# A change to a kernel

A Trainium2 kernel in raw Bass. Each change is traced through the code before it is run; then its result is given, and at the end why.

## The inputs

From the reference program:

~~~python
kernel_name = 'mk_flamingo_gated_d4_seqx_r4_63bc36'
~~~

The reference program's inputs, by name, type and shape:

~~~text
x: float32 [4, 1024, 256]
ctx_1024: float32 [4, 77, 256]
mask_BxSxS2_ik1: int32 [4, 1024, 77]
g_xattn: float32 [4]
g_ffn: float32 [4]
L0_xattn_Wq: float32 [256, 256]
L0_xattn_bq: float32 [256]
L0_xattn_Wk: float32 [256, 256]
L0_xattn_bk: float32 [256]
L0_xattn_Wv: float32 [256, 256]
L0_xattn_bv: float32 [256]
L0_xattn_Wo: float32 [256, 256]
L0_xattn_bo: float32 [256]
L0_ffn_prototypes: float32 [32, 256]
L0_ffn_B: float32 [32, 16, 256]
L0_ffn_A: float32 [32, 256, 16]
L0_ffn_bias: float32 [32, 256]
L0_ffn_temp: float32 []
L1_xattn_w_kv: float32 [256, 2048]
L1_xattn_w_q: float32 [256, 1024]
L1_xattn_w_out1: float32 [1024, 256]
L1_xattn_w_out2: float32 [256, 256]
L1_xattn_gamma: float32 [256]
L1_ffn_w_gate: float32 [1024, 256]
L1_ffn_w_up: float32 [1024, 256]
L1_ffn_w_down: float32 [256, 1024]
L2_xattn_Wk1: float32 [16, 256, 16]
L2_xattn_Wv1: float32 [16, 256, 16]
L2_xattn_Wq1: float32 [16, 256, 16]
L2_xattn_Wo1: float32 [256, 256]
L2_xattn_bo1: float32 [256]
L2_xattn_Wk2: float32 [16, 256, 16]
L2_xattn_Wv2: float32 [16, 256, 16]
L2_xattn_Wq2: float32 [16, 256, 16]
L2_xattn_Wo2: float32 [256, 256]
L2_xattn_bo2: float32 [256]
L2_xattn_Wf: float32 [256, 256]
L2_xattn_bf: float32 [256]
L2_xattn_g1: float32 [256]
L2_xattn_b1: float32 [256]
L2_xattn_g2: float32 [256]
L2_xattn_b2: float32 [256]
L2_xattn_g3: float32 [256]
L2_xattn_b3: float32 [256]
L2_ffn_router_indices: int32 [512, 2]
L2_ffn_routing_weights: float32 [512, 8]
L2_ffn_gate_up_proj: float32 [8, 256, 512]
L2_ffn_gate_up_proj_bias: float32 [8, 512]
L2_ffn_down_proj: float32 [8, 256, 256]
L2_ffn_down_proj_bias: float32 [8, 256]
L3_xattn_Wq: float32 [256, 256]
L3_xattn_bq: float32 [256]
L3_xattn_Wk: float32 [256, 256]
L3_xattn_bk: float32 [256]
L3_xattn_Wv: float32 [256, 256]
L3_xattn_bv: float32 [256]
L3_ffn_gate_kernel: float32 [256, 8]
L3_ffn_w0_kernel: float32 [8, 256, 512]
L3_ffn_w1_kernel: float32 [8, 256, 512]
L3_ffn_wo_kernel: float32 [8, 512, 256]
~~~

## The kernel

This version passes the check below. Parts that the changes do not touch are left out, as marked.

~~~python
from contextlib import ExitStack
import concourse.bass as bass
from concourse import mybir
import numpy as np
P = 128
D = 256
KD = D // P
B, S = 4, 1024
T = B * S // P
TB = S // P
CH = 4
CT = CH * P
NC = 77
H = 16
# ... lines 15 to 46 left out
        self.sem, self.base, self.k = sem, start, 0
    def enter(self, base):
        self.base, self.k = base, 0
# ... lines 50 to 81 left out
def load_stage(chip, dram):
    nc = chip.nc
    with ExitStack() as ctx:
# ... lines 85 to 103 left out
        def _(pool):
# ... lines 105 to 109 left out
            nc.gpsimd.affine_select(out=chip.ident[:], in_=chip.ident[:], compare_op=ALU.not_equal, fill=1.0,
                                    base=0, pattern=[[-1, P]], channel_multiplier=1)
# ... lines 112 to 117 left out
def fold_stage(chip, dram):
# ... lines 119 to 122 left out
    with ExitStack() as ctx:
        def sb(name, shape, dt=F32):
            return ctx.enter_context(nc.sbuf_tensor(f"L1_{name}", shape, dt))
# ... lines 126 to 135 left out
        rs, nm, nb = sb("rs", [P, 2, CH]), sb("nm", [P, 2, CH]), sb("nb", [P, 2, CH])
# ... lines 137 to 147 left out
        stats_done, rstd_done, xn_done = sem("stats_done"), sem("rstd_done"), sem("xn_done")
        ring_full, ring_free = sem("ring_full"), sem("ring_free")
        s_full, shifted, exp_done, inv_done, p_done = sem("s_full"), sem("shifted"), sem("exp_done"), sem("inv_done"), sem("p_done")
        t_full, t_free = sem("t_full"), sem("t_free")
        stats2_done, rstd2_done, norm2_done, x_done = sem("stats2_done"), sem("rstd2_done"), sem("norm2_done"), sem("x_done")
        dve_step, pool_step = sem("dve_step"), sem("pool_step")
# ... lines 154 to 189 left out
        def _(pe):
# ... lines 191 to 201 left out
            def project(kind, name):
                for m in range(HH):
                    o = pre(kind, m)
                    for k in range(KD):
                        mm = nc.tensor.matmul(o[:, 0:B * NC], w[name][:, k, m * P:(m + 1) * P], chip.ctxT[:, k, :], start=(k == 0), stop=(k == KD - 1))
                    mm.then_inc(filled_pre, 1)
# ... lines 208 to 385 left out
        def _(dve):
# ... lines 387 to 412 left out
            def unit(U):
                dve.wait_ge(s_full, U + 1)
                s = S_ps[U % 2][:, :, 0:BK].rearrange("p a (h k) -> p a h k", k=NC)
                m = mx[:, U % 2, :].rearrange("p (a h) -> p a h", a=2)
                link(nc.vector.tensor_reduce(m, s, AX.X, ALU.max))
                if U >= PBUF:
                    dve.wait_ge(t_full, U - PBUF + 1)
                nc.vector.tensor_tensor(prob[:, U % PBUF, :].rearrange("p (a h k) -> p a h k", a=2, k=NC), s,
                                        wide(m.unsqueeze(3), [P, 2, 4, NC]), ALU.subtract).then_inc(shifted, 1)
# ... lines 422 to 486 left out
def attend_stage(chip, dram, kind):
# ... lines 488 to 491 left out
    masked = normed = kind == "L0"
    G, UNITS = T // CH, 2 * T
    BIG = -1e30
    with ExitStack() as ctx:
        def sb(name, shape, dt=F32):
            return ctx.enter_context(nc.sbuf_tensor(f"{kind}_{name}", shape, dt))
# ... lines 498 to 510 left out
        if normed:
            stat, mv, rs, ve = sb("stat", [P, 2, CH, 6]), sb("mv", [P, 2, CH, 2]), sb("rs", [P, 2, CH]), sb("ve", [P, 2, CH])
            nm, nb = sb("nm", [P, 2, CH]), sb("nb", [P, 2, CH])
            gvec = sb("gvec", [P, D])
        if masked:
            mask_i, maskb, identb = sb("mask_i", [P, TB, NC], I32), sb("maskb", [P, 2, TB, NC], BF16), sb("identb", [P, P], BF16)
# ... lines 517 to 519 left out
        stats_done, rstd_done, xn_done = sem("stats_done"), sem("rstd_done"), sem("xn_done")
        ring_full, ring_free = sem("ring_full"), sem("ring_free")
        s_full, shifted, exp_done, inv_done, p_done = sem("s_full"), sem("shifted"), sem("exp_done"), sem("inv_done"), sem("p_done")
        t_full, t_free = sem("t_full"), sem("t_free")
        x_done, stored = sem("x_done"), sem("stored")
        dve_step, pool_step = sem("dve_step"), sem("pool_step")
# ... lines 526 to 579 left out
        def _(pe):
# ... lines 581 to 587 left out
            def project():
                for m in range(2):
                    o = bank(FILL["k", m])
                    for k in range(KD):
                        mm = nc.tensor.matmul(o[:, 0:B * NC], w[f"{kind}_Wk"][:, k, m * P:(m + 1) * P], chip.ctxT[:, k, :],
                                              start=(k == 0), stop=(k == KD - 1))
                    mm.then_inc(ring_full, 1)
# ... lines 595 to 692 left out
        def _(act):
# ... lines 694 to 697 left out
            def project():
                for m in range(2):
                    o = filled(FILL["k", m])
                    if masked:
                        nc.scalar.activation(kT[:, m, :], o[:, 0:B * NC], ACT.Identity, bias=chip.col("L0_xattn_bk")[:, m:m + 1]).then_inc(ring_free, 1)
                    else:
                        nc.scalar.activation(kT[:, m, :], o[:, 0:B * NC], ACT.Copy).then_inc(ring_free, 1)
# ... lines 705 to 740 left out
            def normalise(g, i):
# ... lines 742 to 746 left out
                nc.scalar.activation(xn[:, i, :], chip.x[:, (CH * g + i) * D:(CH * g + i + 1) * D], ACT.Identity, bias=nb[:, j, i:i + 1],
                                     scale=rs[:, j, i:i + 1]).then_inc(xn_done, 1)
# ... lines 749 to 783 left out
        def _(dve):
# ... lines 785 to 788 left out
            def stats(g, half):
# ... lines 790 to 792 left out
                if half:
# ... lines 794 to 797 left out
                    ins.then_inc(stats_done, 1)
# ... lines 799 to 805 left out
            def masks(b):
                dve.wait_ge(mask_in, 16 * (b + 1))
                nc.vector.tensor_scalar(maskb[:, b % 2], mask_i[:], 0.0, BIG, ALU.is_equal, ALU.mult).then_inc(masks_done, 1)
            def unit(U):
                dve.wait_ge(s_full, U + 1)
                s = S_ps[U % 2][:, :, 0:BK].rearrange("p a (h k) -> p a h k", k=NC)
                m = mx[:, U % 2, :].rearrange("p (a h) -> p a h", a=2)
                link(nc.vector.tensor_reduce(m, s, AX.X, ALU.max))
                if U >= PBUF:
                    dve.wait_ge(t_full, U - PBUF + 1)
                nc.vector.tensor_tensor(prob[:, U % PBUF, :].rearrange("p (a h k) -> p a h k", a=2, k=NC), s,
                                        wide(m.unsqueeze(3), [P, 2, 4, NC]), ALU.subtract).then_inc(shifted, 1)
            def total(U):
                dve.wait_ge(exp_done, U + 1)
# ... lines 820 to 848 left out
        def _(pool):
            step = Count(pool_step)
            def link(ins):
                ins.then_inc(pool_step, 1)
                pool.wait_ge(pool_step, step.up())
            def rstd(g):
                j = g % 2
                pool.wait_ge(stats_done, g + 1)
# ... lines 857 to 860 left out
                nc.gpsimd.tensor_tensor(nb[:, j, :], nm[:, j, :], rs[:, j, :], ALU.mult).then_inc(rstd_done, 1)
# ... lines 862 to 880 left out
            if masked:
                nc.gpsimd.tensor_copy(identb[:], chip.ident[:]).then_inc(identb_done, 1)
# ... lines 883 to 941 left out
def experts_stage(chip, dram):
# ... lines 943 to 946 left out
    with ExitStack() as ctx:
        def sb(name, shape, dt=F32):
            return ctx.enter_context(nc.sbuf_tensor(f"L0F_{name}", shape, dt))
# ... lines 950 to 975 left out
        def _(pe):
# ... lines 977 to 982 left out
            def turn_x(t, p):
                pe.wait_ge(s["xn_done"], t + 1)
# ... lines 985 to 988 left out
            def project(t, p):
                pe.wait_ge(s["xT_free"], t + 2)
                pe.wait_ge(s["d_free"], t + 1)
                for k in range(KD):
                    mm = nc.tensor.matmul(d_ps[:, 0:NE], xT[:, p, k, :], w["L0F_protoT"][:, k, :], start=(k == 0), stop=(k == KD - 1))
                mm.then_inc(s["d_full"], 1)
                pe.wait_ge(s["hg_done"], t + 1)
                for k in range(KD):
                    mm = nc.tensor.matmul(h_ps[p][:], xT[:, p, k, :], w["L0F_BT"][:, k, :], start=(k == 0), stop=(k == KD - 1))
                mm.then_inc(s["h_full"], 1)
# ... lines 999 to 1016 left out
        def _(act):
            for n in ("xT_free", "d_free", "hT_free", "gT_free", "o_free"):
                act.sem_inc(s[n], 1)
            def copy_x(t, p):
                act.wait_ge(s["xn_done"], t + 1)
# ... lines 1022 to 1044 left out
        def _(dve):
# ... lines 1046 to 1058 left out
            def stats(t, p):
# ... lines 1060 to 1062 left out
                nc.vector.bn_aggr(mv[:, p, :], stat[:, p, :]).then_inc(s["stats_done"], 1)
                link.leave()
            def normalise(t, p):
                dve.wait_ge(s["rstd_done"], t + 1)
                nc.vector.tensor_scalar(xn[:, p, :], tile_of(chip, t), mv[:, p, 0:1], rs[:, p:p + 1],
                                        ALU.subtract, ALU.mult).then_inc(s["xn_done"], 1)
# ... lines 1069 to 1095 left out
        def _(pool):
# ... lines 1097 to 1100 left out
            def rstd(t, p):
                link.enter(0, t)
                pool.wait_ge(s["stats_done"], t + 1)
                chip.settle(pool)
                link(nc.gpsimd.tensor_scalar(ve[:, p:p + 1], mv[:, p, 1:2], 1e-5, None, ALU.add))
                nc.gpsimd.tensor_tensor(rs[:, p:p + 1], ve[:, p:p + 1], chip.neghalf[:, 0:1], ALU.pow).then_inc(s["rstd_done"], 1)
# ... lines 1107 to 1131 left out
def ternary_stage(chip, dram):
# ... lines 1133 to 1137 left out
    with ExitStack() as ctx:
        def sb(name, shape, dt=F32):
            return ctx.enter_context(nc.sbuf_tensor(f"L1F_{name}", shape, dt))
# ... lines 1141 to 1147 left out
        identb = sb("identb", [P, P], BF16)
# ... lines 1149 to 1244 left out
        def _(dve):
# ... lines 1246 to 1263 left out
            def stats(t, q):
# ... lines 1265 to 1268 left out
                nc.vector.bn_aggr(mv[:, p, :], stat[:, p, :]).then_inc(s["stats_done"], 1)
                link.leave()
            def normalise(t, q):
                p = q % 2
                link.enter(1, t)
                dve.wait_ge(s["rstd_done"], t + 1)
                link(nc.vector.tensor_scalar(xn[:, p, :], tile_of(chip, t), mv[:, p, 0:1], rs[:, p:p + 1], ALU.subtract, ALU.mult))
                nc.vector.tensor_reduce(am[:, p:p + 1], xn[:, p, :], AX.X, ALU.max, apply_absolute_value=True).then_inc(s["xn_done"], 1)
# ... lines 1277 to 1302 left out
        def _(pool):
# ... lines 1304 to 1311 left out
            def rstd(t, q):
                p = q % 2
                link.enter(0, t)
                pool.wait_ge(s["stats_done"], t + 1)
                chip.settle(pool)
                link(nc.gpsimd.tensor_scalar(ve[:, p:p + 1], mv[:, p, 1:2], 1e-5, None, ALU.add))
                nc.gpsimd.tensor_tensor(rs[:, p:p + 1], ve[:, p:p + 1], chip.neghalf[:, 0:1], ALU.pow).then_inc(s["rstd_done"], 1)
                link.leave()
            def scale_x(t, q):
                p = q % 2
                link.enter(1, t)
                pool.wait_ge(s["xn_done"], t + 1)
# ... lines 1324 to 1347 left out
def routed_stage(chip, dram):
    nc = chip.nc
    E, F, SEQ = 8, 256, 512
# ... lines 1351 to 1353 left out
    with ExitStack() as ctx:
        def sb(name, shape, dt=F32):
            return ctx.enter_context(nc.sbuf_tensor(f"L2F_{name}", shape, dt))
# ... lines 1357 to 1387 left out
        def _(pe):
            pe.sem_inc(s["gu_full"], 2)
            for i in range(NT):
                pe.wait_ge(s["xn_done"], i + 1)
# ... lines 1392 to 1446 left out
        def _(dve):
# ... lines 1448 to 1454 left out
            ins.then_inc(s["stats_done"], 1)
# ... lines 1456 to 1464 left out
            dve.wait_ge(s["rstd_done"], 1)
            for i in range(NT):
                nc.vector.tensor_scalar(xn[:, i, :], chip.x[:, i * D:(i + 1) * D], mv[:, i, 0:1], rs[:, i:i + 1],
                                        ALU.subtract, ALU.mult).then_inc(s["xn_done"], 1)
# ... lines 1469 to 1498 left out
        def _(pool):
            pool.wait_ge(s["stats_done"], 1)
            nc.gpsimd.tensor_scalar(ve[:], mv[:, :, 1], 1e-5, None, ALU.add).then_inc(s["pool_step"], 1)
            pool.wait_ge(s["pool_step"], 1)
            nc.gpsimd.tensor_tensor(rs[:], ve[:], chip.neghalf[:, 0:NT], ALU.pow).then_inc(s["rstd_done"], 1)
# ... lines 1504 to 1506 left out
def front_stage(chip, dram, a):
    nc, w = chip.nc, chip.w
    G, E = T // CH, 8
# ... lines 1510 to 1512 left out
    with ExitStack() as ctx:
        def sb(name, shape, dt=F32):
            return ctx.enter_context(nc.sbuf_tensor(f"L3_{name}", shape, dt))
# ... lines 1516 to 1526 left out
        pT = free[0:NC, used:used + 2 * CT].rearrange("p (j t) -> p j t", j=2)
# ... lines 1528 to 1532 left out
        rs, nm, nb = sb("rs", [P, 2, 2, CH]), sb("nm", [P, 2, CH]), sb("nb", [P, 2, CH])
        pre_full, pre_copied, v_done = sem("pre_full"), sem("pre_copied"), sem("v_done")
        stats1_done, rstd1_ve, rstd1_rs, xn1_done = sem("stats1_done"), sem("rstd1_ve"), sem("rstd1_rs"), sem("xn1_done")
        stats2_done, rstd2_ve, rstd2_rs, rstd2_done, xn2_done = sem("stats2_done"), sem("rstd2_ve"), sem("rstd2_rs"), sem("rstd2_done"), sem("xn2_done")
        t_full, t_copied, s_full, max_done, exp_done = sem("t_full"), sem("t_copied"), sem("s_full"), sem("max_done"), sem("exp_done")
# ... lines 1538 to 1574 left out
        def _(pe):
# ... lines 1576 to 1578 left out
            for m in range(KD):
# ... lines 1580 to 1582 left out
                mm.then_inc(pre_full, 1)
            for half in range(2):
# ... lines 1585 to 1589 left out
                mm.then_inc(pre_full, 1)
            pe.wait_ge(pre_copied, 2)
            for m in range(KD):
                for k in range(KD):
                    mm = nc.tensor.matmul(o_ps[m][:, 0:B * NC], w["L3_WqT"][:, k, m * P:(m + 1) * P], kT[:, k, :], start=(k == 0), stop=(k == KD - 1))
                mm.then_inc(pre_full, 1)
            for k in range(KD):
                mm = nc.tensor.matmul(pT_ps[0:1, 0:B * NC], chip.col("L3_xattn_bq")[:, k:k + 1], kT[:, k, :], start=(k == 0), stop=(k == KD - 1))
            mm.then_inc(pre_full, 1)
            pe.wait_ge(v_done, B)
            def scores(g):
                b = g // 2
                pe.wait_ge(t_copied, TURN[1, g, KD - 1] + 1)
                if g >= 1:
                    pe.wait_ge(exp_done, g)
# ... lines 1605 to 1613 left out
            def turn(which, g, k):
# ... lines 1615 to 1621 left out
                mm.then_inc(t_full, 1)
            def turn_p(g):
                pe.wait_ge(exp_done, g + 1)
# ... lines 1625 to 1663 left out
        def _(act):
            for m in range(KD):
                act.wait_ge(pre_full, m + 1)
                nc.scalar.activation(kT[:, m, :], o_ps[m][:, 0:B * NC], ACT.Identity, bias=chip.col("L3_xattn_bk")[:, m:m + 1]).then_inc(pre_copied, 1)
            for m in range(KD):
                act.wait_ge(pre_full, 5 + m)
                nc.scalar.activation(fold[:, m, :], o_ps[m][:, 0:B * NC], ACT.Copy).then_inc(pre_copied, 1)
            act.wait_ge(pre_full, 7)
            nc.scalar.activation(fbias[:].rearrange("p b n -> p (b n)"), pT_ps[0:1, 0:B * NC], ACT.Copy).then_inc(pre_copied, 1)
            def exp(g):
# ... lines 1674 to 1679 left out
                ins.then_inc(exp_done, 1)
            def copy_x(which, g, k):
                u = TURN[which, g, k]
                act.wait_ge(t_full, u + 1)
# ... lines 1684 to 1687 left out
            def copy_p(g):
# ... lines 1689 to 1691 left out
                nc.scalar.activation(pT[:, g % 2, :], pT_ps[0:NC, :], ACT.Copy).then_inc(p_copied, 1)
            def normalise(g):
                act.wait_ge(rstd2_done, g + 1)
                if g >= 2:
                    act.wait_ge(t_full, TURN[2, g - 2, KD - 1] + 1)
                    act.wait_ge(xn_out[g % 2], 16 * (g // 2))
                for n in range(CH):
                    nc.scalar.activation(xn2[:, g % 2, n, :], tile(g, n), ACT.Identity, scale=rs[:, 1, g % 2, n:n + 1],
                                         bias=nb[:, g % 2, n:n + 1]).then_inc(xn2_done, 1)
# ... lines 1701 to 1715 left out
        def _(dve):
# ... lines 1717 to 1739 left out
            def add(g):
                dve.wait_ge(exp_done, g + 1)
# ... lines 1742 to 1747 left out
            for i in range(-2, G + 1):
# ... lines 1749 to 1755 left out
                if i == -2:
                    for half in range(2):
                        dve.wait_ge(pre_full, 3 + half)
# ... lines 1759 to 1762 left out
        def _(pool):
# ... lines 1764 to 1777 left out
            def normalise(g):
                rstd(0, g)
                if g >= 2:
                    pool.wait_ge(t_full, TURN[1, g - 2, KD - 1] + 1)
                    chip.settle(pool)
                for n in range(CH):
                    nc.gpsimd.tensor_scalar(xn1[:, g % 2, n, :], tile(g, n), mv[:, 0, g % 2, n, 0:1], rs[:, 0, g % 2, n:n + 1],
                                            ALU.subtract, ALU.mult).then_inc(xn1_done, 1)
            def bias(g):
                rstd(1, g)
                nc.gpsimd.tensor_tensor(nb[:, g % 2, :], nm[:, g % 2, :], rs[:, 1, g % 2, :], ALU.mult).then_inc(rstd2_done, 1)
# ... lines 1789 to 1795 left out
def self_stage(chip, dram):
    nc, w = chip.nc, chip.w
    BIG = -1e30
    SK = 1.0 / 32.0
    HD = D // H
    KR = 6 * HD
    MR = KR + 2
    QUADS = H // 4
# ... lines 1804 to 1809 stand in the diff
    TURN_AT = 9
    with ExitStack() as ctx:
        def sb(name, shape, dt=F32):
            return ctx.enter_context(nc.sbuf_tensor(f"L2S_{name}", shape, dt))
        def ps(name, shape, dt=F32):
            return ctx.enter_context(nc.psum_tensor(f"L2S_{name}", shape, dt))
        s_ps = [ps(f"s_ps{i}", [P, S]) for i in range(2)]
        t_ps = [ps(f"t_ps{i}", [P, 512]) for i in range(2)]
# ... lines 1818 to 1820 left out
        xn = sb("xn", [P, TB, D])
        xT = sb("xT", [P, KD, S])
        part = sb("part", [P, 2, 3, S], BF16)
        q6 = sb("q6", [MR, 2, 4, S], BF16)
        k6 = sb("k6", [MR, 2, 4, S], BF16)
        v = sb("v", [P, TB, H * VC + 32 - VC])
        pT = sb("pT", [P, 2, 4, 512])
        attT = pT[:, 0, :, :].rearrange("p j t -> p (j t)").rearrange("p (k t) -> p k t", k=KD)
# ... lines 1829 to 1841 stand in the diff
        s["mrow_in"] = chip.queued["mrow_in"]
        block = ctx.enter_context(nc.Block())
        R_USES = 3 * QUADS
        def uses_of_r(more):
            order = []
            for q in range(QUADS):
                order += ([("o", q - 1, 1)] if q else []) + [("o", q, 0)]
                order += [("m", q + 1)] if q + 1 < QUADS or more else []
            order += [("o", QUADS - 1, 1)]
            return {use: n + 1 for n, use in enumerate(order)}
        def nothing(*a):
            pass
        def self_walk(more, peak=nothing, turn_max=nothing, unit=nothing, values=nothing, copy_out=nothing,
                      turn_out=nothing, norm=nothing, turn_x=nothing, project=nothing, make_v=nothing, finish=nothing):
            for q in range(QUADS):
                pending = list(range(NP)) if q + 1 < QUADS or more else []
                for st in range(NS):
                    share = pending[:SHARE[q > 0][st]]
                    pending = pending[SHARE[q > 0][st]:]
                    for j in range(4):
                        unit(q, st, j)
                        for n in share[j:j + 1]:
                            peak(q + 1, n)
                    for n in share[4:]:
                        peak(q + 1, n)
                    before = (q, st - 1) if st else (q - 1, NS - 1)
                    if before[0] >= 0:
                        values(*before)
                        if before[1] in (TB // 2 - 1, NS - 1):
                            copy_out(before[0], STEPS[before[1]][0])
                    if st == TB // 2 + 1:
                        turn_out(q, 0)
                    if st == 1 and q:
                        turn_out(q - 1, 1)
                    if st == TURN_AT and (q + 1 < QUADS or more):
                        turn_max(q + 1)
                    if (q, st) == (1, 8):
                        norm()
                    if more:
                        if (q, st) == (1, 10):
                            turn_x()
                        if (q, st) == (1, 11):
                            project(0)
                        if (q, st) == (2, 10):
                            project(1)
            values(QUADS - 1, NS - 1)
            copy_out(QUADS - 1, 1)
            turn_out(QUADS - 1, 1)
            if more:
                make_v()
            finish()
        def before_all(norm=nothing, turn_x=nothing, project=nothing, make_v=nothing, peak=nothing, turn_max=nothing):
            norm()
            turn_x()
            project(0)
            project(1)
            make_v()
            for n in range(NP):
                peak(0, n)
            turn_max(0)
        def low(st):
            c, kt = STEPS[st]
            return max(0, (kt - 4 * c) * P)
        FILLS, COPIES = lambda b: 8 + 12 * b, lambda b: 8 + 10 * b
        @block.sync
        def _(sp):
# ... lines 1908 to 1917 left out
            def batch(b, more):
                nb = 0 if b is None else b + 1
                def write(f):
                    which, m = f % 2, f // 2
                    sp.wait_ge(s["split_done"], 4 * nb + f + 2)
                    chip.settle(sp)
                    for p in range(3):
                        for qq in range(2):
                            at = p if which == 0 else 2 - p
                            sp.dma_start(dram["parts"][bass.ds(nb * 2 + which, 1), 2 * m + qq, at, :, :, :].rearrange("o d h s -> (o d h) s"),
                                         part[64 * qq:64 * qq + 64, f % 2, p, :]).then_inc(s[f"written{which}"], 16)
                def written(batch, half):
                    for which in range(2):
                        sp.wait_ge(s[f"written{which}"], (2 * batch + 1 + half) * 96)
# ... lines 1932 to 1943 left out
                for q in range(2, QUADS + 2 if more else QUADS):
                    done = b * QUADS * NS * 4 + (q - 2) * NS * 4
                    of, own = (b, q) if q < QUADS else (b + 1, q - QUADS)
                    if q == 2:
                        written(b, 1)
                    sp.wait_ge(s["t_full"], done + 4 * (TB // 2))
                    chip.settle(sp)
                    if q == QUADS:
                        written(b + 1, 0)
                    load(of, own, "q", lowc, s[f"loaded_low{q % 2}"])
                    sp.wait_ge(s["t_full"], done + 4 * TB)
                    chip.settle(sp)
                    load(of, own, "k", lowc, s[f"loaded_low{q % 2}"])
                    sp.wait_ge(s["t_full"], done + 4 * NS)
                    chip.settle(sp)
                    load(of, own, "q", highc, s[f"loaded_high{q % 2}"])
                    load(of, own, "k", highc, s[f"loaded_high{q % 2}"])
                    if more and q in (3, QUADS):
# ... lines 1962 to 1967 left out
                chip.settle(sp)
                sp.sem_inc(s["att_free"], 1)
            batch(None, True)
            with sp.Fori(0, B - 1) as b:
                batch(b, True)
            batch(B - 1, False)
        @block.tensor
        def _(pe):
# ... lines 1976 to 1982 stand in the diff
                fills, copies, rests = (0, 0, 0) if b is None else (FILLS(b), COPIES(b), 4 * b + 4)
                R_AT = uses_of_r(more)
                rbase = 0 if b is None else 1 + R_USES * b
                if b is None:
                    R_AT = {("m", 0): 1}
                b0 = 0 if b is None else b
                def turn_x():
                    nb = 0 if b is None else b + 1
                    if b is not None:
                        pe.wait_ge(s["mx_done"], NP * (QUADS * b + 3) + 2)
                    pe.wait_ge(s["xn_done"], TB * nb + TB)
                    for dh in range(KD):
                        for i in range(TB):
                            mm = nc.tensor.transpose(s_ps[dh][:, i * P:(i + 1) * P], xn[:, i, dh * P:(dh + 1) * P], chip.ident[:])
                        mm.then_inc(s["pre_full"], 1)
                def project(m):
                    if m == 0:
                        pe.wait_ge(s["act_pre"], copies + 2)
                    elif b is not None:
                        pe.wait_ge(s["mx_done"], NP * (QUADS * b + 4) + 2)
                    else:
                        pe.wait_ge(s["rest_done"], rests + 2)
                    for f in range(2):
                        for c in range(2):
                            for k in range(KD):
                                mm = nc.tensor.matmul(s_ps[f][:, c * 512:(c + 1) * 512], w[("L2S_Wq", "L2S_Wk")[f]][:, k, m * P:(m + 1) * P],
                                                      xT[:, k, c * 512:(c + 1) * 512], start=(k == 0), stop=(k == KD - 1))
                        mm.then_inc(s["pre_full"], 1)
                def make_v():
                    if b is None:
                        pe.wait_ge(s["rest_done"], rests + 4)
                    else:
                        pe.wait_ge(s["mx_done"], NP * (QUADS * b + 5) + 2)
                    for half in range(2):
# ... lines 2017 to 2021 left out
                        mm.then_inc(s["pre_full"], 1)
                def peak(q, n):
                    i, hs = PEAKS[n]
                    number = NP * (QUADS * b0 + q) + n
                    if n == 0:
                        pe.wait_ge(s[f"loaded_low{q % 2}"], 96 * (2 * b0 + q // 2 + 1))
                        if q == 0:
                            pe.wait_ge(s["act_pre"], 8)
                        if q == 1:
                            pe.wait_ge(s["y_done"], 2 * b0 + 1)
                            pe.wait_ge(s["act_pre"], copies)
                        if q == 3 and more:
                            pe.wait_ge(s["rest_done"], rests + 2)
                        if q == 4:
                            pe.wait_ge(s["rest_done"], rests + 4)
# ... lines 2037 to 2040 left out
                    for z, h in enumerate(hs):
                        lhs = q6[0:KR, q % 2, h, i * P:(i + 1) * P]
                        end = (i + 1) * P
                        for c in range(0, end, 512):
                            e = min(end, c + 512)
                            nc.tensor.matmul(o[:, z * 512 + c:z * 512 + e], lhs, k6[0:KR, q % 2, h, c:e], start=True, stop=(e < end))
                        mm = nc.tensor.matmul(o[:, z * 512 + end - P:z * 512 + end], identb[:], cmask[:], start=False, stop=True)
                    mm.then_inc(s["s_full"], 1)
                def turn_max(q):
                    pe.wait_ge(s["r_free"], rbase + R_AT["m", q])
                    pe.wait_ge(s["mx_done"], NP * (QUADS * b0 + q + 1) + 2)
                    nc.tensor.transpose(r_ps[0:4 * TB, 0:P], mx[:, q % 2, :, :].rearrange("p h i -> p (h i)"), chip.ident[:]).then_inc(s["r_full"], 1)
                def unit(q, st, j):
                    c, kt = STEPS[st]
                    number = ((QUADS * b + q) * NS + st) * 4 + j
                    if st == 0 and j == 0:
# ... lines 2057 to 2073 stand in the diff
                    for j in range(4):
                        h = 4 * q + j
                        mm = nc.tensor.matmul(o_ps[32 * j:32 * j + 32, lo:512], v[:, kt, h * VC:h * VC + 32], pT[:, st % 2, j, lo:512],
                                              start=(kt == 0), stop=(kt == last))
                    mm.then_inc(s["pv_done"], 1)
                def turn_out(q, c):
                    pe.wait_ge(s["r_free"], rbase + R_AT["o", q, c])
                    pe.wait_ge(s["o_copied"], 2 * (QUADS * b + q) + c + 2)
# ... lines 2082 to 2084 left out
                def finish():
                    pe.wait_ge(s["r_free"], rbase + R_AT["o", QUADS - 1, 1] + 1)
                    if more:
                        pe.wait_ge(s["act_pre"], copies + 8)
                    else:
                        pe.wait_ge(s["mx_done"], NP * QUADS * B + 2)
                    for dh in range(KD):
                        for i in range(TB):
                            mm = nc.tensor.transpose(s_ps[dh][:, i * P:(i + 1) * P], att[:, i, dh * P:(dh + 1) * P], chip.ident[:])
                        mm.then_inc(s["pre_full"], 1)
                    pe.wait_ge(s["act_pre"], copies + (10 if more else 2))
                    for half in range(2):
# ... lines 2097 to 2101 left out
                        mm.then_inc(s["pre_full"], 1)
                if b is None:
                    before_all(turn_x=turn_x, project=project, make_v=make_v, peak=peak, turn_max=turn_max)
                else:
                    self_walk(more, peak, turn_max, unit, values, nothing, turn_out, nothing, turn_x, project, make_v, finish)
# ... lines 2107 to 2111 left out
        def _(act):
            act.sem_inc(s["exp_done"], 2)
            act.sem_inc(s["o_copied"], 1)
            def batch(b, more):
                fills = 0 if b is None else FILLS(b)
                nb = 0 if b is None else b + 1
                R_AT = uses_of_r(more)
                def copy(dst, src):
                    nc.scalar.activation(dst, src, ACT.Copy).then_inc(s["act_pre"], 1)
                def turn_x():
                    for f in range(2):
                        act.wait_ge(s["pre_full"], fills + f + 1)
                        copy(xT[:, f, :], s_ps[f][:])
                def project(m):
                    for f in range(2):
                        act.wait_ge(s["pre_full"], fills + 2 * m + f + 3)
                        if m or b is not None:
                            act.wait_ge(s[f"written{f}"], (2 * nb + m) * 96)
                        copy(part[:, f, 0, :], s_ps[f][:])
                def make_v():
                    act.wait_ge(s["ones_done"], 1)
                    for f in range(2):
                        act.wait_ge(s["pre_full"], fills + f + 7)
                        copy(v[:, 4 * f:4 * f + 4, 0:H * VC].rearrange("p t (h c) -> p t h c", c=VC)[:, :, :, 0:HD],
                             s_ps[f][:].rearrange("p (t h d) -> p t h d", t=4, d=HD))
                def unit(q, st, j):
                    step = (QUADS * b + q) * NS + st
                    act.wait_ge(s["t_full"], 4 * step + j + 1)
                    if q == 0 and st == 0 and j == 0:
                        act.wait_ge(s["pre_full"], fills)
                    if j == 0:
                        if st < 2 and q == 0:
                            act.wait_ge(s["pv_done"], QUADS * NS * b + 1)
                        else:
                            act.wait_ge(s["pv_done"], step)
                    lo = low(st)
                    nc.scalar.activation(pT[:, st % 2, j, lo:512], t_ps[j % 2][:, lo:512], ACT.Exp, scale=SK).then_inc(s["exp_done"], 1)
                def copy_out(q, c):
                    act.wait_ge(s["pv_done"], (QUADS * b + q) * NS + (TB // 2 if c == 0 else NS) + 1)
# ... lines 2151 to 2153 left out
                def finish():
                    for f in range(2):
                        act.wait_ge(s["pre_full"], fills + (8 if more else 0) + f + 1)
                        copy(attT[:, f, :], s_ps[f][:])
                if b is None:
                    before_all(turn_x=turn_x, project=project, make_v=make_v)
                else:
                    self_walk(more, unit=unit, copy_out=copy_out, turn_x=turn_x, project=project, make_v=make_v, finish=finish)
            batch(None, True)
            with act.Fori(0, B - 1) as b:
                batch(b, True)
            batch(B - 1, False)
        @block.vector
        def _(dve):
            step = Count(s["dve_step"])
# ... lines 2169 to 2177 stand in the diff
            def batch(b, more):
                step.enter(0 if b is None else 2 + PER * b)
                nb = 0 if b is None else b + 1
                b0 = 0 if b is None else b
                R_AT = {("m", 0): 1} if b is None else uses_of_r(more)
                rbase = 0 if b is None else 1 + R_USES * b
                fills, copies = (0, 0) if b is None else (FILLS(b), COPIES(b))
                def norm():
                    if b is not None:
                        link(nc.vector.tensor_copy(xres, xn[:]))
                    if not more:
                        return
                    for i in range(TB):
                        ins = nc.vector.bn_stats(stat[:, i, :], chip.x[:, bass.ds((TB * nb + i) * D, D)])
                    link(ins)
                    chip.settle(dve)
                    for i in range(TB):
                        ins = nc.vector.bn_aggr(mv[:, i, :], stat[:, i, :])
                    ins.then_inc(s["stats_done"], 1)
                    dve.wait_ge(s["rstd_done"], nb + 1)
# ... lines 2198 to 2208 stand in the diff
                    if len(hs) == 2:
                        src = s_ps[n % 2][:].rearrange("p (h k) -> p h k", h=2)[:, :, 0:(i + 1) * P]
                        dst = mx[:, q % 2, hs[0]:hs[0] + 2, i]
                    else:
                        src, dst = s_ps[n % 2][:, 0:(i + 1) * P], mx[:, q % 2, hs[0], i:i + 1]
                    nc.vector.tensor_reduce(dst, src, AX.X, ALU.max).then_inc(s["mx_done"], 1)
                def turn_max(q):
                    dve.wait_ge(s["r_full"], rbase + R_AT["m", q] + 1)
                    if q:
                        dve.wait_ge(s["mrow_in"], 32 * (QUADS * b + q))
                    link(nc.vector.tensor_scalar(mrow[:, 0, :], r_ps[0:4 * TB, 0:P], -1.0, None, ALU.mult))
                    nc.vector.scalar_tensor_tensor(out=mrow[:, 1, :], in0=r_ps[0:4 * TB, 0:P], scalar=-1.0, in1=mrow[:, 0, :],
                                                   op0=ALU.mult, op1=ALU.subtract).then_inc(s["r_free"], 1)
# ... lines 2222 to 2228 left out
                def finish():
                    for half in range(2):
                        y = att[:, 4 * half:4 * half + 4, :]
                        dve.wait_ge(s["pre_full"], fills + (8 if more else 0) + 3 + half)
# ... lines 2233 to 2246 left out
                    for i in range(TB):
                        ins = nc.vector.tensor_scalar(att[:, i, :], att[:, i, :], mv[:, i, 0:1], rs[:, i:i + 1], ALU.subtract, ALU.mult)
# ... lines 2249 to 2251 left out
                if b is None:
                    before_all(norm=norm, project=project, peak=peak, turn_max=turn_max)
                    assert step.k == 2
                else:
                    self_walk(more, peak, turn_max, turn_out=turn_out, norm=norm, project=project, finish=finish)
                    assert step.k == PER - (0 if more else 2), step.k
            batch(None, True)
            with dve.Fori(0, B - 1) as b:
                batch(b, True)
            batch(B - 1, False)
# ... lines 2262 to 2280 stand in the diff
                    pool.wait_ge(s[sem_in], number)
                    chip.settle(pool)
                    nc.gpsimd.tensor_scalar(ve[:], mv[:, :, 1], eps, None, ALU.add).then_inc(s["pool_step"], 1)
                    pool.wait_ge(s["pool_step"], own + k)
                    nc.gpsimd.tensor_tensor(rs[:], ve[:], chip.neghalf[:, 0:TB], ALU.pow).then_inc(s[sem_out], 1)
# ... lines 2286 to 2300 stand in the diff
                    for p in range(2):
                        nc.gpsimd.dma_start(q6[KR + p:KR + p + 1, q % 2, :, :].rearrange("o h (i t) -> o (h i) t", t=P),
                                            mrow[:, p, :]).then_inc(s["mrow_in"], 16)
# ... lines 2304 to 2312 stand in the diff
            batch(B - 1, False)
def mixture_stage(chip, dram):
    nc = chip.nc
    E, F = 8, 512
    FK = F // P
    BLOCKS = T * P * 2 // P + E - 1
    NJ = BLOCKS + 1
    TE = T * E
    with ExitStack() as outer, ExitStack() as routing:
# ... lines 2322 to 2326 left out
        before, ranked, tri = keep("before", [P, P]), keep("before_b", [P, P], BF16), keep("tri_b", [P, 2, T + 1, E], BF16)
# ... lines 2328 to 2331 left out
        weights_in, wg_in, made = (outer.enter_context(nc.semaphore(f"L3F_{n}")) for n in ("weights_in", "wg_in", "made"))
        def consts(pool):
# ... lines 2334 to 2337 left out
            nc.gpsimd.iota(iota_r[:], [[1, P]], base=0, channel_multiplier=0, allow_small_or_imprecise_dtypes=True)
            nc.gpsimd.iota(jota[:], [[1, NJ]], base=0, channel_multiplier=0, allow_small_or_imprecise_dtypes=True)
# ... lines 2340 to 2345 left out
            nc.gpsimd.affine_select(out=trif, in_=trif, compare_op=ALU.is_ge, fill=0.0, base=-1, pattern=[[-P, 2], [E, T + 1], [1, E]],
                                    channel_multiplier=-1).then_inc(made, 1)
# ... lines 2348 to 2359 left out
def place_tokens(chip, dram, a):
    nc = chip.nc
    E, NJ, l_ps = a["E"], a["NJ"], a["l_ps"]
    TE, PAIRS, PART = T * E, 2 * T, 16
    with ExitStack() as ctx:
        def sb(name, shape, dt=F32):
            return ctx.enter_context(nc.sbuf_tensor(f"L3R_{name}", shape, dt))
# ... lines 2367 to 2369 left out
        top, is_top, ranked, first, hot = sb("top", [P, 2, T]), sb("is_top", [P, T, E]), sb("ranked", [P, T, E]), sb("first", [P, 2, T]), sb("hot", [P, 2, T, E])
        rest, both, counts = sb("rest", [P, T, E]), sb("both", [P, TE], BF16), sb("counts", [P, 2, P], BF16)
# ... lines 2372 to 2400 left out
            nc.tensor.matmul(c_ps[:, 0:TE], a["before"][:], both[:], start=False, stop=True, skip_group_check=True).then_inc(s["placed"], 1)
# ... lines 2402 to 2418 left out
        def _(dve):
# ... lines 2420 to 2436 left out
            nc.vector.tensor_tensor(share[:, 1, :], top[:, 1, :], top[:, 0, :], ALU.subtract).then_inc(s["share_raw"], 1)
# ... lines 2438 to 2453 left out
            def spread(c):
                part = slice(c * PART, (c + 1) * PART)
                nc.vector.tensor_tensor(spots[:, part, :], wide(a["iota_r"][:].unsqueeze(1), [P, PART, P]), wide(spot[:, part].unsqueeze(2), [P, PART, P]),
                                        ALU.is_equal).then_inc(s["spots_done"], 1)
            def weigh(c):
                part = slice(c * PART, (c + 1) * PART)
# ... lines 2460 to 2490 left out
        def _(pool):
            pool.wait_ge(s["line_done"], 1)
            chip.settle(pool)
            for c in range(PAIRS // PART):
                part = slice(c * PART, (c + 1) * PART)
                nc.gpsimd.tensor_tensor(lines[:, part, :], wide(a["jota"][:].unsqueeze(1), [P, PART, NJ]), wide(line[:, part].unsqueeze(2), [P, PART, NJ]),
                                        ALU.subtract).then_inc(s["spot_done"], 1)
def expert_blocks(chip, dram, a):
    nc = chip.nc
    E, F, FK, NJ, BLOCKS = a["E"], a["F"], a["FK"], a["NJ"], a["BLOCKS"]
# ... lines 2501 to 2503 left out
        def sb(name, shape, dt=F32):
            return ctx.enter_context(nc.sbuf_tensor(f"L3B_{name}", shape, dt))
# ... lines 2506 to 2610 left out
def post_stage(chip, dram):
# ... lines 2612 to 2614 left out
    with ExitStack() as ctx:
        def sb(name, shape, dt=F32):
            return ctx.enter_context(nc.sbuf_tensor(f"L2P_{name}", shape, dt))
# ... lines 2618 to 2666 left out
        def _(dve):
# ... lines 2668 to 2673 left out
            def stats(t, q):
# ... lines 2675 to 2678 left out
                nc.vector.bn_aggr(mv[:, 0, q, :], stat[:, 0, q, :]).then_inc(s["stats_done"], 1)
                link.leave()
            def normalise(t, q):
                link.enter(3, t)
                dve.wait_ge(s["rstd_done"], t + 1)
# ... lines 2684 to 2711 left out
        def _(pool):
            nc.gpsimd.tensor_scalar(gain[:], chip.vec("L2_xattn_g3"), 1.0, gate, ALU.mult, ALU.mult).then_inc(s["pool_step"], 1)
            nc.gpsimd.tensor_scalar(shift[:], chip.vec("L2_xattn_b3"), 1.0, gate, ALU.mult, ALU.mult).then_inc(s["pool_step"], 1)
            pool.wait_ge(s["pool_step"], 2)
            pool.sem_inc(s["gains_done"], 1)
            link = Links(pool, s["pool_step"], [0, 0, 1, 0, 0, 0, 1, 0], start=2)
            def rstd(which, phase):
                def go(t, q):
                    link.enter(phase, t)
                    pool.wait_ge(s[("stats_done", "stats2_done")[which]], t + 1)
                    chip.settle(pool)
                    link(nc.gpsimd.tensor_scalar(ve[:, which, q:q + 1], mv[:, which, q, 1:2], 1e-6, None, ALU.add))
                    nc.gpsimd.tensor_tensor(rs[:, which, q:q + 1], ve[:, which, q:q + 1], chip.neghalf[:, 0:1], ALU.pow
                                            ).then_inc(s[("rstd_done", "rstd2_done")[which]], 1)
# ... lines 2726 to 2741 left out
def build(nc, dram):
    ctx = ExitStack()
    with ctx:
# ... lines 2745 to 2768 left out
        chip.settled = {str(e.engine): ctx.enter_context(nc.semaphore(f"settled{i}")) for i, e in enumerate((nc.vector, nc.gpsimd, nc.scalar, nc.sync, nc.tensor))}
# ... lines 2770 to 2795 left out
def lay_out(a):
# ... lines 2797 to 2804 left out
    own = (slots[None, :, 0] * P + p[:, None]) // NC == slots[None, :, 1]
# ... lines 2806 to 2865 left out
~~~

## The check

Each version is built for the chip and then run in the instruction-level simulator with its race detector on. The run must end, and the outputs must be finite and agree with the reference within bounds. A version can fail by a data race, a semaphore race, a deadlock, NaN or inf, wrong values, a read of memory that it has not written, or a refusal by the build. The simulator fills memory that was never written with NaN and refuses most reads of bytes that still belong to an earlier tile.

## Change 1, to the kernel above

~~~diff
--- before.py
+++ after.py
@@ -1804,6 +1804,7 @@
     VC = HD + 1
     STEPS = [(0, kt) for kt in range(TB // 2)] + [(1, kt) for kt in range(TB)]
     NS = len(STEPS)
+    DIAGONAL = [st for st, (c, kt) in enumerate(STEPS) if kt >= 4 * c]
     PEAKS = [(i, hs) for i in range(TB) for hs in (((0, 1), (2, 3)) if i < TB // 2 else ((0,), (1,), (2,), (3,)))]
     NP = len(PEAKS)
     SHARE = ((0, 0, 0, 2, 7, 5, 4, 3, 3, 0, 0, 0), (3, 2, 1, 2, 4, 4, 3, 3, 2, 0, 0, 0))
@@ -1829,13 +1830,13 @@
         behind = chip.arena[:, ZONE_B + 6 * D:ZONE_B + 6 * D + 2 * TB * D]
         rest = behind[:, 0:2 * S].rearrange("p (r t) -> p r t", r=2)
         xres = behind[:, 2 * S:].rearrange("p (t d) -> p t d", d=D)
-        cmask, cmaskT, identb = sb("cmask", [P, P], BF16), sb("cmaskT", [P, P], BF16), sb("identb", [P, P], BF16)
+        cmask, identb = sb("cmask", [P, P], BF16), sb("identb", [P, P], BF16)
         mx = sb("mx", [P, 2, 4, TB])
         mrow = sb("mrow", [4 * TB, 2, P], BF16)
         oT = sb("oT", [P, 512])
         rc = sb("rc", [P, 4, 4])
         att = sb("att", [P, TB, D])
-        names = """const_done ones_done stats_done rstd_done xn_done pre_full act_pre rest_done split_done written0 written1 loaded_low0 loaded_low1
+        names = """const_done ones_done k_ones stats_done rstd_done xn_done pre_full act_pre rest_done mid_done split_done masked written0 written1 loaded_low0 loaded_low1
             loaded_high0 loaded_high1 s_full mx_done r_full r_free t_full exp_done pv_done o_copied att_free y_done
             rstd2_done stats2_done norm_done a_done a_out pool_step dve_step""".split()
         s = {n: ctx.enter_context(nc.semaphore(f"L2S_{n}")) for n in names}
@@ -1976,7 +1977,7 @@
             for name in WEIGHTS["L2S"]:
                 pe.wait_ge(chip.w_in[name], 16)
             pe.wait_ge(s["const_done"], 1)
-            pe.wait_ge(s["ones_done"], 1)
+            pe.wait_ge(s["k_ones"], 1)
             pe.sem_inc(s["pv_done"], 1)
             pe.sem_inc(s["r_full"], 1)
             def batch(b, more):
@@ -2057,17 +2058,15 @@
                         pe.wait_ge(s["mrow_in"], 32 * (QUADS * b + q + 1))
                     pe.wait_ge(s["exp_done"], number + 1)
                     o, lo = t_ps[j % 2], low(st)
-                    diagonal = kt >= 4 * c
-                    mm = nc.tensor.matmul(o[:, lo:512], k6[:, q % 2, j, kt * P:(kt + 1) * P], q6[:, q % 2, j, c * 512 + lo:(c + 1) * 512],
-                                          start=True, stop=not diagonal)
-                    if diagonal:
-                        mm = nc.tensor.matmul(o[:, lo:lo + P], identb[:], cmaskT[:], start=False, stop=True)
-                    mm.then_inc(s["t_full"], 1)
+                    nc.tensor.matmul(o[:, lo:512], k6[:, q % 2, j, kt * P:(kt + 1) * P], q6[:, q % 2, j, c * 512 + lo:(c + 1) * 512],
+                                     start=True, stop=True).then_inc(s["t_full"], 1)
                 def values(q, st):
                     c, kt = STEPS[st]
                     step = (QUADS * b + q) * NS + st
                     last = 3 if c == 0 else TB - 1
                     pe.wait_ge(s["exp_done"], 4 * step + 4 + 2)
+                    if st in DIAGONAL:
+                        pe.wait_ge(s["masked"], 4 * (TB * (QUADS * b + q) + DIAGONAL.index(st) + 1))
                     if kt == 0:
                         pe.wait_ge(s["o_copied"], 2 * (QUADS * b + q) + c + 1)
                     lo = low(st)
@@ -2169,9 +2168,8 @@
             def link(ins):
                 ins.then_inc(s["dve_step"], 1)
                 dve.wait_ge(s["dve_step"], step.up())
-            nc.vector.memset(v[:], 1.0)
-            nc.vector.memset(k6[KR:MR], 1.0).then_inc(s["ones_done"], 1)
             dve.sem_inc(s["mx_done"], 2)
+            dve.sem_inc(s["split_done"], 1)
             dve.sem_inc(s["r_free"], 1)
             dve.sem_inc(s["y_done"], 1)
             PER = 2 + QUADS + 2 * QUADS + 5
@@ -2198,11 +2196,20 @@
                     for i in range(TB):
                         nc.vector.tensor_scalar(xn[:, i, :], chip.x[:, bass.ds((TB * nb + i) * D, D)], mv[:, i, 0:1], rs[:, i:i + 1],
                                                 ALU.subtract, ALU.mult).then_inc(s["xn_done"], 1)
+                    if b is None:
+                        nc.vector.memset(v[:], 1.0).then_inc(s["ones_done"], 1)
                 def project(m):
                     for f in range(2):
                         dve.wait_ge(s["act_pre"], copies + 3 + 2 * m + f)
-                        dve.wait_ge(s["split_done"], 4 * nb + max(2 * m + f - 1, 0) + 1)
+                        n = 4 * nb + 2 * m + f + 1
+                        dve.wait_ge(s["split_done"], n)
                         nc.vector.tensor_tensor(rest[:, f, :], s_ps[f][:], part[:, f, 0, :], ALU.subtract).then_inc(s["rest_done"], 1)
+                        dve.wait_ge(s["rest_done"], n)
+                        if m or b is not None:
+                            dve.wait_ge(s[f"written{f}"], (2 * nb + m) * 96)
+                        nc.vector.tensor_copy(part[:, f, 1, :], rest[:, f, :]).then_inc(s["mid_done"], 1)
+                        dve.wait_ge(s["mid_done"], n)
+                        nc.vector.tensor_tensor(part[:, f, 2, :], rest[:, f, :], part[:, f, 1, :], ALU.subtract).then_inc(s["split_done"], 1)
                 def peak(q, n):
                     i, hs = PEAKS[n]
                     dve.wait_ge(s["s_full"], NP * (QUADS * b0 + q) + n + 1)
@@ -2262,19 +2269,18 @@
         @block.gpsimd
         def _(pool):
             nc.gpsimd.memset(cmask[:], 0.0)
-            nc.gpsimd.memset(cmaskT[:], 0.0)
             nc.gpsimd.tensor_copy(identb[:], chip.ident[:]).then_inc(s["pool_step"], 1)
             pool.wait_ge(s["pool_step"], 1)
             nc.gpsimd.affine_select(out=cmask[:], in_=cmask[:], compare_op=ALU.is_ge, fill=BIG, base=0,
-                                    pattern=[[-1, P]], channel_multiplier=1)
-            nc.gpsimd.affine_select(out=cmaskT[:], in_=cmaskT[:], compare_op=ALU.is_ge, fill=BIG, base=0,
-                                    pattern=[[1, P]], channel_multiplier=-1).then_inc(s["const_done"], 1)
-            pool.sem_inc(s["split_done"], 1)
+                                    pattern=[[-1, P]], channel_multiplier=1).then_inc(s["const_done"], 1)
+            pool.wait_ge(s["const_done"], 1)
+            nc.gpsimd.memset(k6[KR:MR], 1.0).then_inc(s["k_ones"], 1)
+            pool.wait_ge(s["k_ones"], 1)
             first = 1
-            PER = 6
+            PER = 2
             def batch(b, more):
                 nb = 0 if b is None else b + 1
-                own = first if b is None else first + 5 + PER * b
+                own = first if b is None else first + 1 + PER * b
                 R_AT = {("m", 0): 1} if b is None else uses_of_r(more)
                 rbase = 0 if b is None else 1 + R_USES * b
                 def rstd(sem_in, sem_out, number, k, eps):
@@ -2286,15 +2292,13 @@
                 def norm():
                     if more:
                         rstd("stats_done", "rstd_done", nb + 1, 1, 1e-5)
-                def project(m):
-                    for f in range(2):
-                        pool.wait_ge(s["rest_done"], 4 * nb + 2 * m + f + 1)
-                        if m or b is not None:
-                            pool.wait_ge(s[f"written{f}"], (2 * nb + m) * 96)
+                def unit(q, st, j):
+                    if st in DIAGONAL:
+                        pool.wait_ge(s["exp_done"], ((QUADS * b + q) * NS + st) * 4 + j + 3)
                         chip.settle(pool)
-                        nc.gpsimd.tensor_scalar(part[:, f, 1, :], rest[:, f, :], 1.0, None, ALU.mult).then_inc(s["pool_step"], 1)
-                        pool.wait_ge(s["pool_step"], own + 2 + 2 * m + f)
-                        nc.gpsimd.tensor_tensor(part[:, f, 2, :], rest[:, f, :], part[:, f, 1, :], ALU.subtract).then_inc(s["split_done"], 1)
+                        edge = pT[:, st % 2, j, low(st):low(st) + P]
+                        nc.gpsimd.affine_select(out=edge, in_=edge, compare_op=ALU.is_ge, fill=0.0, base=0,
+                                                pattern=[[1, P]], channel_multiplier=-1).then_inc(s["masked"], 1)
                 def turn_max(q):
                     pool.wait_ge(s["r_free"], rbase + R_AT["m", q] + 1)
                     chip.settle(pool)
@@ -2304,9 +2308,9 @@
                 def finish():
                     rstd("stats2_done", "rstd2_done", b + 1, PER if more else 1, 1e-6)
                 if b is None:
-                    before_all(norm=norm, project=project, turn_max=turn_max)
+                    before_all(norm=norm, turn_max=turn_max)
                 else:
-                    self_walk(more, turn_max=turn_max, norm=norm, project=project, finish=finish)
+                    self_walk(more, unit=unit, turn_max=turn_max, norm=norm, finish=finish)
             batch(None, True)
             with pool.Fori(0, B - 1) as b:
                 batch(b, True)
~~~

### Trace

1. Hunks in order.
   - `DIAGONAL` is added, a list of step indices.
   - `cmaskT` is dropped; `k_ones`, `mid_done` and `masked` join the semaphores.
   - The PE start waits on `k_ones` in place of `ones_done`.
   - `unit` on PE loses the mask matmul into `t_ps`; `values` gains a wait on `masked`.
   - The DVE start loses both memsets and gains a `split_done` increment.
   - DVE `norm` gains the memset of `v`; DVE `project` gains the two split instructions on `part` and `rest`.
   - Pool loses `cmaskT` and its `project`, gains the `k6[KR:MR]` memset and a `unit` that selects in `pT`; `PER` becomes 2 and `own` uses `first + 1`.

2. `DIAGONAL` values. `STEPS` is (0,0..3) then (1,0..7), so NS is 12. `kt >= 4*c` holds for steps 0-3 and for 8-11 (kt 4..7), eight entries, equal to TB. Step 8 has `low` = 0, step 11 has 384, so the edge `low:low+P` stays within 512.

3. Mask sense. In `t_ps` the partitions are keys (`k6` is the stationary operand) and columns are queries. `pattern=[[1, P]], channel_multiplier=-1` gives t - p, kept at >= 0, so key <= query survives and the rest becomes 0.0. This is the same predicate the removed `cmaskT` used. The row sum comes from the ones column of `v` through the same matmul, so the denominator sees the zeros too.

4. Does Pool select before the exponent has landed? ACT starts with `act.sem_inc(s["exp_done"], 2)`, so unit number n leaves n+3. Pool waits `((QUADS*b+q)*NS+st)*4 + j + 3`. First trip: 3, met by the first Exp only. Unit (0,8,2): n=34, wait 37. Last: b=3, q=3, st=11, j=3: n=767, wait 770, the last value reached. Closed.

5. Does PE read before the select? `values` waits `masked` at 4*(8*(QUADS*b+q)+index+1). First: 4, after four selects. Step 8 of q=0: index 4, wait 20 = 16+4. Last: 4*(8*15+8)=512, the total of 16 quads times 32. Each wait asks for all selects issued so far by that step, and all come from one queue. Closed.

6. Can the next Exp overwrite a half while Pool selects in it? ACT for step s waits `pv_done` >= s; `pv_done` starts at 1, so values through s-2 are done, and those waited on `masked`. For q=0, st<2 the wait is 48*b+1, every value of the prior batch. `attT`, an alias of `pT[:, 0]`, is written in ACT `finish` after `pre_full`, which PE raises after its last `values`. Ordered.

7. Masking after the exponent leaves raw scores in the upper triangle, with the row maximum still taken over causal keys by `peak`. Can Exp overflow? It needs (s - max)/32 above about 88, a gap near 2800 in the raw score. Query 0 has a single key under its maximum, so the gap is not bounded by zero. The weights and inputs are not printed. Even an infinity would be replaced, because `affine_select` puts `fill=0.0` at those places rather than multiplying. This stays a residual risk only if an intermediate infinity is refused.

8. Does Pool block a cycle at `turn_max`? Pool order is units through (q,9), then `turn_max(q+1)`, then units of 10. PE reaches its `turn_max(q+1)` after `values(q, 8)`, needing selects of step 8, already earlier on Pool. PE then waits `r_free` and `mx_done`, from DVE. DVE gets `r_full` and raises `r_free`, which frees Pool. `values(q,9)` comes after on PE and needs selects of step 9, before Pool's block. No cycle.

9. Does `norm` at (1,8) make one? Pool reaches it after the selects of (1,8), which need Exp of (1,8), which need PE units interleaved with peaks. DVE does those peaks before its own `norm`. DVE raises `stats_done` and waits `rstd_done`; Pool's wait is on exactly that. PE's `turn_x` at (1,10) follows. Free of a cycle.

10. Pool counts. `identb` gives 1. Prologue `rstd`: own=1, wait 2. b=0: own=2, `norm` waits 3, `finish` with k=PER waits 4. b=2: own 6, waits 7 and 8. Last: own=2+6=8, `finish` k=1 waits 9, the ninth increment. `turn_max` uses `mrow_in`, not `pool_step`. Agreement throughout.

11. DVE `project` counts. `split_done` starts at 1. nb=0, m=0, f=0: n=1, wait 1 met; subtract makes `rest_done` 1; `mid_done` 1; `split_done` 2. f=1: n=2. Last of the prologue n=4, leaving 5. nb=1: n=5 begins. SP waits 4*nb+f+2, which is 2 for its first write: after part 2 of that fill. PE waits `rests + 2` on `rest_done`, 2 and 4 in the prologue: unchanged. `split_done` now has both its increments on DVE, the `sem_inc` first, so n=1 cannot be met by another.

12. Hazards on `rest` and `part`. `rest[:, f]` is rewritten only after `split_done` n, so the readers of n-2 are complete. The Vector engine page warns that its drain does not make a dependent read safe; the waits on `rest_done` and `mid_done` between the three instructions supply the semaphore. The overwrite of `part[:, f, 1]` waits `written{f}` at (2*nb+m)*96, six DMAs of 16 each per write, the full count the DMA page asks for. ACT waits for the same number before `part[:, f, 0]`, and DVE waits on that ACT copy, so no new blocking arises.

13. Legality. `tensor_copy` fp32 to bf16 in SBUF and a mixed-dtype subtract are ordinary DVE work; the subtract was on Pool with the same operands. The new select is SBUF only, so Pool's ban on PSUM, stated by the Trainium skill's PSUM page, is not touched. `k6[KR:MR]` is partitions 96-97, start 96.

14. First-write questions. Who sets the ones in `v`? DVE `norm` with `b is None`, raising `ones_done`; ACT `make_v` waits for it before copying. PE dropped its own wait, yet `peak(0,0)` waits `act_pre` 8, after both `make_v` copies, which followed `ones_done`; `values` comes later. The `k6` ones: PE waits `k_ones` at the start. `cmask` and `identb`: `const_done` follows the `pool_step` wait. No reader of `cmaskT` remains in the printed lines. `link` counts on DVE are untouched, since the new instructions use `then_inc` alone, so the `assert step.k == 2` holds: one in `norm`, one in `turn_max`.

15. The body of `chip.settle` is left out; the new Pool `unit` calls it as its neighbours do. The new DVE instructions do not, but have direct waits for every producer.

16. Weighing: no fault is found on the printed lines. The riskiest access is Pool's in-place select on `pT`, closed by the `masked` wait in `values` and ACT's `pv_done` wait. The remaining doubt is the unbounded exponent above the diagonal. The forecast is a pass.

Verdict before the run: it passes the check (chance of passing: 80 in 100).

### Result

The version passed the check. It also gave the right result on a Trainium2 chip.

## Why change 1 passed

A near version failed with a data race:

~~~text
RaceCondition: Serialization hazard (Pool instruction with Q7 core 0 writing SBUF partitions 96-111 then Pool instruction with Q7 core 6 writing SBUF partitions 96-111): the earlier instruction is Pool instruction #1050 and engine Pool is only synchronized with Pool instructions through #1049 when the current instruction issues; two Q7 cores both reading, or both writing, the same 16 SBUF partitions at the same time can corrupt data and hang the Pool engine (seen on trn2 hardware). Make the Pool engine wait for the earlier instruction's completion before it issues the current one.
Earlier instruction:
[cut]
~~~

From that version to this one:

~~~diff
--- before.py
+++ after.py
@@ -1837,5 +1837,5 @@
         rc = sb("rc", [P, 4, 4])
         att = sb("att", [P, TB, D])
-        names = """const_done ones_done stats_done rstd_done xn_done pre_full act_pre rest_done mid_done split_done masked written0 written1 loaded_low0 loaded_low1
+        names = """const_done ones_done k_ones stats_done rstd_done xn_done pre_full act_pre rest_done mid_done split_done masked written0 written1 loaded_low0 loaded_low1
             loaded_high0 loaded_high1 s_full mx_done r_full r_free t_full exp_done pv_done o_copied att_free y_done
             rstd2_done stats2_done norm_done a_done a_out pool_step dve_step""".split()
@@ -1978,5 +1978,5 @@
                 pe.wait_ge(chip.w_in[name], 16)
             pe.wait_ge(s["const_done"], 1)
-            pe.wait_ge(s["ones_done"], 2)
+            pe.wait_ge(s["k_ones"], 1)
             pe.sem_inc(s["pv_done"], 1)
             pe.sem_inc(s["r_full"], 1)
@@ -2129,5 +2129,5 @@
                         copy(part[:, f, 0, :], s_ps[f][:])
                 def make_v():
-                    act.wait_ge(s["ones_done"], 2)
+                    act.wait_ge(s["ones_done"], 1)
                     for f in range(2):
                         act.wait_ge(s["pre_full"], fills + f + 7)
@@ -2275,5 +2275,6 @@
                                     pattern=[[-1, P]], channel_multiplier=1).then_inc(s["const_done"], 1)
             pool.wait_ge(s["const_done"], 1)
-            nc.gpsimd.memset(k6[KR:MR], 1.0).then_inc(s["ones_done"], 1)
+            nc.gpsimd.memset(k6[KR:MR], 1.0).then_inc(s["k_ones"], 1)
+            pool.wait_ge(s["k_ones"], 1)
             first = 1
             PER = 2
~~~

The place most likely to break is `nc.gpsimd.memset(k6[KR:MR], 1.0)`, which the change moves to Pool. `KR` is 6*16 = 96, so the operand starts at partition 96 and `MR` is 98. By the message, Pool's Q7 cores are counted from an operand's start partition: core 0 handles this memset, while core 6 handles partitions 96-111 of an operand starting at 0.

In the near version the memset raised `ones_done` and Pool did not wait for its completion afterwards. The message names core 0 writing 96-111, then core 6 writing them, with Pool synchronized only through #1049 while the earlier instruction is #1050. The second is likely the first `tensor_scalar` into `ve[:]` in `rstd`; its declaration is left out. Its wait on `stats_done` comes from DVE, which that Pool memset does not precede by any printed wait.

Here `.then_inc(s["k_ones"], 1)` and `pool.wait_ge(s["k_ones"], 1)` make Pool wait for completion. On the other side, `pool.wait_ge(s["const_done"], 1)` holds the memset behind the 128-partition `affine_select`. The Trainium skill's GPSIMD page says consecutive Pool instructions are no barrier between cores; the counting from the start partition comes from the message. Before the change the memset ran on DVE, so these Pool cores never met there.

The trace in hindsight. Steps 4 to 6 close the new select correctly: waits 3, 37 and 770 on `exp_done`, 4, 20 and 512 on `masked`, and `pv_done` before reuse. Steps 10 and 11 also recount correctly.

The gap is the Pool handoff. Step 13 notes "start 96", and step 14 covers only PE's `k_ones` wait; neither asks which Q7 cores touch 96-111 in the neighbouring Pool instructions, nor cites Pool's own `k_ones` wait.

Step 15 names the left-out body of `chip.settle`, and step 3 takes the normalisation from partly unseen lines. The run settles step 7's doubt about overflow for these inputs only.

To carry over. When an instruction whose operand starts at a nonzero partition moves to Pool, check for a completion wait both before and after it against Pool neighbours that touch the same 16 partitions through a different Q7 core.
